# A change to a kernel

A Trainium2 kernel in Tile for eight cores. Each change is traced through the code before it is run; then its result is given, and at the end why.

## The inputs

From the reference program:

~~~python
kernel_name = 'mk_audio_tower_d1_tok_audfeat768_r4_4d8de6'
~~~

The reference program's inputs, by name, type and shape, before any split over the cores:

~~~text
x: bfloat16 [64, 125, 192]
L0_tok_w: bfloat16 [192, 192]
L0_attn_w_qkv: bfloat16 [192, 576]
L0_attn_b_qkv: bfloat16 [576]
L0_attn_w_l: bfloat16 [12, 12]
L0_attn_b_l: bfloat16 [12]
L0_attn_w_w: bfloat16 [12, 12]
L0_attn_b_w: bfloat16 [12]
L0_attn_w_proj: bfloat16 [192, 192]
L0_attn_b_proj: bfloat16 [192]
L0_ffn_gate_weight: bfloat16 [16, 192]
L0_ffn_Wg: bfloat16 [16, 768, 192]
L0_ffn_Wu: bfloat16 [16, 768, 192]
L0_ffn_Wd: bfloat16 [16, 192, 768]
L0_ffn_Ws_g: bfloat16 [384, 192]
L0_ffn_Ws_u: bfloat16 [384, 192]
L0_ffn_Ws_d: bfloat16 [192, 384]
~~~

## The kernel

This version passes the check below.

~~~python
import concourse.bass as bass
import concourse.tile as tile
from concourse import mybir
F32 = mybir.dt.float32
BF = mybir.dt.bfloat16
F16 = mybir.dt.float16
I32 = mybir.dt.int32
U32 = mybir.dt.uint32
ALU = mybir.AluOpType
ACTF = mybir.ActivationFunctionType
AX = mybir.AxisListType
AXES = ("core_a", "core_b", "hbm")
GROUPS = [list(range(8))]
P = 128
H = 12
C = 192
KC = 96
NV = 62
CAP = 496
SQ = 124
NT = 16
ITERS = 6
ND = 640
NTOK = 3968
def input_shard_spec():
    return {
        "x": (AXES, None, None),
        "L0_ffn_Wg": (AXES, None, None),
        "L0_ffn_Wu": (AXES, None, None),
        "L0_ffn_Wd": (AXES, None, None),
    }
def kernel(tc, ins, outs):
    nc = tc.nc
    pid = nc.partition_id()
    out = outs[0]
    x = ins["x"]
    from contextlib import ExitStack
    with ExitStack() as es:
        cst = es.enter_context(tc.tile_pool(name="cst", bufs=1))
        wk = es.enter_context(tc.tile_pool(name="wk", bufs=2))
        ps = es.enter_context(tc.tile_pool(name="ps", bufs=2, space=bass.MemoryType.PSUM))
        dr = es.enter_context(tc.tile_pool(name="dr", bufs=1, space=bass.MemoryType.DRAM))
        def mm(shape, dt=F32):
            return ps.tile(shape, dt, name="mm", tag="mm", bufs=2)
        def big(shape, dt=F32):
            return ps.tile(shape, dt, name="big", tag="big", bufs=2)
        def tpt(shape, dt=BF):
            return ps.tile(shape, dt, name="tp", tag="tp", bufs=2)
        pa = tc.alloc_tile_pool(name="pa", bufs=1)
        xw = pa.tile([P, 4, 2 * C], BF, name="xw")
        xr = x[:, 0:124, :].rearrange("(j b) (n i) c -> b n j (i c)", b=2, i=2)
        for b, eng in enumerate((nc.sync, nc.scalar)):
            eng.dma_start(out=xw[b * 64 : b * 64 + NV], in_=xr[b, 0:NV])
            eng.dma_start(out=xw[b * 64 + NV : b * 64 + 64], in_=xr[b, 0:2])
        wt = pa.tile([KC, 2, C], BF, name="wt")
        nc.sync.dma_start(out=wt[:], in_=ins["L0_tok_w"][:, :].rearrange("(k p) d -> p k d", p=KC))
        wqkv = pa.tile([KC + 1, 2, 3 * C], BF, name="wqkv")
        nc.scalar.dma_start(out=wqkv[0:KC], in_=ins["L0_attn_w_qkv"][:, :].rearrange("(k p) d -> p k d", p=KC))
        nc.scalar.dma_start(out=wqkv[KC : KC + 1, 1, :], in_=ins["L0_attn_b_qkv"][:].unsqueeze(0))
        wgn = cst.tile([P, 2, 6, C], BF, name="wgn")
        wun = cst.tile([P, 2, 6, C], BF, name="wun")
        wdn = cst.tile([KC, 2, 2, 768], BF, name="wdn")
        def load_expert(e):
            nc.sync.dma_start(out=wgn[:, e], in_=ins["L0_ffn_Wg"][e, :, :].rearrange("(p f) d -> p f d", p=P))
            nc.scalar.dma_start(out=wun[:, e], in_=ins["L0_ffn_Wu"][e, :, :].rearrange("(p f) d -> p f d", p=P))
            nc.sync.dma_start(out=wdn[:, e], in_=ins["L0_ffn_Wd"][e, :, :].rearrange("(k p) f -> p k f", p=KC))
        load_expert(0)
        wl = pa.tile([KC, 2, H], BF, name="wl")
        for k in range(2):
            nc.sync.dma_start(
                out=wl[:, k, :],
                in_=ins["L0_attn_w_l"][6 * k : 6 * k + 6, :].unsqueeze(1).to_broadcast([6, 16, H]),
            )
        ww0 = pa.tile([SQ, 7, H], BF, name="ww0")
        wwr = ins["L0_attn_w_w"][:, :].rearrange("(p i) h -> i p h", i=2)
        for i in range(2):
            nc.scalar.dma_start(
                out=ww0[i * NV : (i + 1) * NV, 0:6, :],
                in_=wwr[i].unsqueeze(0).to_broadcast([NV, 6, H]),
            )
        nc.scalar.dma_start(
            out=ww0[:, 6, :], in_=ins["L0_attn_b_w"][:].unsqueeze(0).to_broadcast([SQ, H])
        )
        load_expert(1)
        wproj = pa.tile([KC + 1, 2, C], BF, name="wproj")
        nc.sync.dma_start(out=wproj[0:KC], in_=ins["L0_attn_w_proj"][:, :].rearrange("(k p) d -> p k d", p=KC))
        nc.sync.dma_start(out=wproj[KC : KC + 1, 1, :], in_=ins["L0_attn_b_proj"][:].unsqueeze(0))
        gn = pa.tile([16, C], BF, name="gn")
        nc.sync.dma_start(out=gn[:], in_=ins["L0_ffn_gate_weight"][:, :])
        sgn = cst.tile([P, 3, C], BF, name="sgn")
        sun = cst.tile([P, 3, C], BF, name="sun")
        sdn = cst.tile([KC, 2, 384], BF, name="sdn")
        nc.sync.dma_start(out=sgn[:], in_=ins["L0_ffn_Ws_g"][:, :].rearrange("(p f) d -> p f d", p=P))
        nc.sync.dma_start(out=sun[:], in_=ins["L0_ffn_Ws_u"][:, :].rearrange("(p f) d -> p f d", p=P))
        nc.sync.dma_start(out=sdn[:], in_=ins["L0_ffn_Ws_d"][:, :].rearrange("(k p) f -> p k f", p=KC))
        idB = cst.tile([P, P], BF, name="idB")
        nc.gpsimd.memset(idB[:], 0.0)
        nc.gpsimd.affine_select(out=idB[:], in_=idB[:], compare_op=ALU.not_equal, fill=1.0,
                                base=0, pattern=[[-1, P]], channel_multiplier=1)
        mhalf = cst.tile([P, 4], F32, name="mhalf")
        nc.gpsimd.memset(mhalf[:], -0.5)
        def load_ffn(g, u, d, nf, nm):
            A = cst.tile([P, 2, nf * P], BF, name="wA" + nm)
            B = cst.tile([P, nf * P], BF, name="wB" + nm)
            D = cst.tile([P, nf, C], BF, name="wD" + nm)
            def down(t, a, c0, f):
                for k in range(2):
                    nc.tensor.transpose(t[:, a, c0 + k * KC : c0 + (k + 1) * KC], d[:, k, f::nf], idB[0:KC, 0:KC])
            def pairs(t, a, c0):
                for f in range(nf):
                    nc.tensor.transpose(t[0:64, a, c0 + f * P : c0 + (f + 1) * P], g[:, f, P:C], idB[:])
                    nc.tensor.transpose(t[64:128, a, c0 + f * P : c0 + (f + 1) * P], u[:, f, P:C], idB[:])
            t = big([P, 2, 1024], BF)
            if nf == 6:
                for a, w in enumerate((g, u)):
                    for f in range(nf):
                        nc.tensor.transpose(t[:, a, f * P : (f + 1) * P], w[:, f, 0:P], idB[:])
                nc.scalar.copy(A[:], t[:, :, 0:768])
                t = big([P, 2, 1024], BF)
                pairs(t, 0, 0)
                for f in range(5):
                    down(t, 1, f * C, f)
                down(t, 0, 768, 5)
                nc.scalar.copy(B[:], t[:, 0, 0:768])
                nc.scalar.copy(D[:, 0:5, :].rearrange("p f c -> p (f c)"), t[:, 1, 0:960])
                nc.scalar.copy(D[:, 5, :], t[:, 0, 768:960])
            else:
                for a, w in enumerate((g, u)):
                    for f in range(nf):
                        nc.tensor.transpose(t[:, 0, (a * nf + f) * P : (a * nf + f + 1) * P], w[:, f, 0:P], idB[:])
                pairs(t, 1, 0)
                for f in range(nf):
                    down(t, 1, 384 + f * C, f)
                nc.scalar.copy(A[:].rearrange("p a f -> p (a f)"), t[:, 0, 0:768])
                nc.scalar.copy(B[:], t[:, 1, 0:384])
                nc.scalar.copy(D[:].rearrange("p f c -> p (f c)"), t[:, 1, 384:960])
            return A, B, D
        diff = pa.tile([P, 4, C], BF, name="diff")
        nc.vector.tensor_tensor(diff[:], xw[:, :, 0:C], xw[:, :, C : 2 * C], op=ALU.subtract)
        ssum = pa.tile([P, 4, C], F32, name="ssum")
        nc.vector.tensor_tensor(ssum[:], xw[:, :, 0:C], xw[:, :, C : 2 * C], op=ALU.add)
        dT = pa.tile([KC, 2, 512], BF, name="dT")
        for k in range(2):
            t = tpt([KC, 512], BF)
            for j in range(4):
                nc.tensor.transpose(t[:, j * P : (j + 1) * P], diff[:, j, k * KC : (k + 1) * KC], idB[:])
            (nc.vector.tensor_copy if k == 0 else nc.scalar.copy)(dT[:, k, :], t[:])
        tw = pa.tile([P, 4, C], BF, name="tw")
        h2 = pa.tile([P, 4, C], F32, name="h2")
        for jj in range(2):
            m = mm([P, 2, C])
            for j2 in range(2):
                j = 2 * jj + j2
                for k in range(2):
                    nc.tensor.matmul(m[:, j2, :], dT[:, k, j * P : (j + 1) * P], wt[:, k, :], start=(k == 0), stop=(k == 1))
            nc.scalar.activation(tw[:, 2 * jj : 2 * jj + 2, :], m[:], ACTF.Tanh, scale=0.5)
            td = wk.tile([P, 2, C], F32, name="td")
            nc.vector.tensor_tensor(td[:], tw[:, 2 * jj : 2 * jj + 2, :], diff[:, 2 * jj : 2 * jj + 2, :], op=ALU.mult)
            nc.vector.tensor_tensor(h2[:, 2 * jj : 2 * jj + 2, :], td[:], ssum[:, 2 * jj : 2 * jj + 2, :], op=ALU.add)
        def layernorm(src, dst, eps, nm):
            st = wk.tile([P, 4, 6], F32, name="st")
            mv = wk.tile([P, 4, 2], F32, name="mv")
            rs = wk.tile([P, 4], F32, name="rs")
            ve = wk.tile([P, 4], F32, name="ve")
            for j in range(4):
                nc.vector.bn_stats(st[:, j, :], src[:, j, :])
                nc.vector.bn_aggr(mv[:, j, :], st[:, j, :])
            nc.vector.tensor_scalar(ve[:], mv[:, :, 1], eps, None, op0=ALU.add)
            nc.gpsimd.tensor_tensor(rs[:], ve[:], mhalf[:], op=ALU.pow)
            for j in range(4):
                nc.vector.tensor_scalar(dst[:, j, :], src[:, j, :], mv[:, j, 0:1], rs[:, j : j + 1], op0=ALU.subtract, op1=ALU.mult)
        def tokT(dst, src):
            for k in range(2):
                t = tpt([KC, 512], BF)
                for j in range(4):
                    nc.tensor.transpose(t[:, j * P : (j + 1) * P], src[:, j, k * KC : (k + 1) * KC], idB[:])
                (nc.vector.tensor_copy if k == 0 else nc.scalar.copy)(dst[0:KC, k, :], t[:])
        idF = cst.tile([P, P], F32, name="idF")
        nc.gpsimd.tensor_copy(idF[:], idB[:])
        idN = cst.tile([P, P], BF, name="idN")
        nc.gpsimd.tensor_scalar(idN[:], idB[:], -1.0, None, op0=ALU.mult)
        ones = cst.tile([P, P], BF, name="ones")
        nc.gpsimd.memset(ones[:], 1.0)
        pI = cst.tile([P, 1], I32, name="pI")
        nc.gpsimd.iota(pI[:], pattern=[[0, 1]], base=0, channel_multiplier=1)
        pF = cst.tile([P, 1], F32, name="pF")
        nc.vector.tensor_copy(pF[:], pI[:])
        n64 = cst.tile([P, 1], I32, name="n64")
        nc.vector.tensor_scalar(n64[:], pI[:], 63, None, op0=ALU.bitwise_and)
        tI = cst.tile([P, 1], I32, name="tI")
        nc.vector.tensor_scalar(tI[:], pI[:], 15, None, op0=ALU.bitwise_and)
        tF = cst.tile([P, 1], F32, name="tF")
        nc.vector.tensor_copy(tF[:], tI[:])
        io16 = cst.tile([P, NT], I32, name="io16")
        nc.gpsimd.iota(io16[:], pattern=[[1, NT]], base=0, channel_multiplier=0)
        tsel = cst.tile([P, NT], F16, name="tsel")
        nc.vector.tensor_scalar(tsel[:], io16[:], tF[:], None, op0=ALU.is_equal)
        aexp = cst.tile([P, P], F16, name="aexp")
        nc.gpsimd.memset(aexp[:], 0.0)
        nc.gpsimd.memset(aexp[0:64, 0:64], 1.0)
        nc.gpsimd.memset(aexp[64:128, 64:128], 1.0)
        ahalf = cst.tile([P, P], F16, name="ahalf")
        nc.gpsimd.tensor_scalar(ahalf[:], aexp[:], -0.5, None, op0=ALU.mult)
        rst = cst.tile([P, ITERS], F32, name="rst")
        for i in range(ITERS):
            nc.vector.tensor_scalar(rst[:, i : i + 1], tF[:], 2.0 / 16.0 ** (i + 1), None, op0=ALU.mult)
        onesF = cst.tile([P, P], F32, name="onesF")
        nc.gpsimd.memset(onesF[:], 1.0)
        pre = cst.tile([P, P], F16, name="pre")
        nc.gpsimd.memset(pre[:], 0.0)
        nc.gpsimd.affine_select(out=pre[:], in_=pre[:], compare_op=ALU.is_ge, fill=1.0,
                                base=0, pattern=[[-1, P]], channel_multiplier=1)
        nc.gpsimd.memset(pre[0:64, 64:128], 0.0)
        ioS = cst.tile([P, CAP], F16, name="ioS")
        nc.gpsimd.iota(ioS[:], pattern=[[1, CAP]], base=0, channel_multiplier=0,
                       allow_small_or_imprecise_dtypes=True)
        s1 = cst.tile([P, 4], F32, name="s1")
        nc.gpsimd.iota(s1[:], pattern=[[SQ, 4]], base=1, channel_multiplier=1,
                       allow_small_or_imprecise_dtypes=True)
        sel = cst.tile([16, 2, P], F32, name="sel")
        nc.gpsimd.memset(sel[:], 0.0)
        for a in range(2):
            nc.gpsimd.affine_select(out=sel[:, a, :], in_=sel[:, a, :], compare_op=ALU.not_equal, fill=1.0,
                                    base=a, pattern=[[2, 8], [0, 16]], channel_multiplier=-1)
        zer = cst.tile([P, 768], BF, name="zer")
        nc.gpsimd.memset(zer[:], 0.0)
        Y = nc.dram_tensor("Yacc", [NTOK, C], BF)
        nc.sync.dma_start(
            out=Y[:, :].rearrange("(r p j) c -> p r (j c)", r=8, p=SQ),
            in_=zer[0:SQ].unsqueeze(1).to_broadcast([SQ, 8, 768]),
        )
        xall = dr.tile([NTOK, C], BF, name="xall")
        W0 = load_ffn(wgn[:, 0], wun[:, 0], wdn[:, 0], 6, "0")
        xn = pa.tile([P, 4, C], BF, name="xn")
        layernorm(h2, xn, 4e-5, "a")
        xnT = pa.tile([KC + 1, 2, 512], BF, name="xnT")
        nc.gpsimd.memset(xnT[KC : KC + 1], 1.0)
        tokT(xnT, xn)
        xnD = pa.tile([KC + 1, 2, 8, 2, NV], BF, name="xnD")
        for k in range(2):
            for i in range(2):
                nc.gpsimd.tensor_copy(xnD[:, k, :, i, :], xnT[:, k, :].rearrange("p (b n) -> p b n", n=64)[:, :, 0:NV])
        qT = pa.tile([KC, 2, 512], BF, name="qT")
        kT = pa.tile([KC, 2, 512], BF, name="kT")
        for a in (0, 2, 1, 3):
            m = mm([KC, 512])
            for k in range(2):
                nc.tensor.matmul(m[:], wqkv[0 : KC + k, k, a * KC : (a + 1) * KC], xnT[0 : KC + k, k, :], start=(k == 0), stop=(k == 1))
            if a < 2:
                nc.vector.tensor_copy(qT[:, a, :], m[:])
            else:
                nc.scalar.copy(kT[:, a - 2, :], m[:])
        qs = pa.tile([KC, 2, H, 512], BF, name="qs")
        wlF = pa.tile([KC, 2, H], F32, name="wlF")
        nc.vector.tensor_scalar(wlF[:], wl[:], 0.25, None, op0=ALU.mult)
        for g in range(H):
            for k in range(2):
                if g in (2, 5, 8, 11):
                    nc.scalar.activation(qs[:, k, g, :], qT[:, k, :], ACTF.Copy, scale=wlF[:, k, g : g + 1])
                else:
                    nc.vector.tensor_scalar(qs[:, k, g, :], qT[:, k, :], wlF[:, k, g : g + 1], None, op0=ALU.mult)
        W1 = load_ffn(wgn[:, 1], wun[:, 1], wdn[:, 1], 6, "1")
        t = tpt([P, 32])
        nc.tensor.transpose(t[:, 0:16], gn[:, 0:P], idB[0:16, 0:16])
        nc.tensor.transpose(t[0:64, 16:32], gn[:, P:C], idB[0:16, 0:16])
        gT = cst.tile([P, 2, 16], BF, name="gT")
        nc.vector.tensor_copy(gT[:, 0], t[:, 0:16])
        nc.vector.tensor_copy(gT[0:64, 1], t[0:64, 16:32])
        ww = pa.tile([SQ, 7, H, 16], BF, name="ww")
        nc.gpsimd.tensor_copy(ww[:, 0:6], ww0[:, 0:6].unsqueeze(3).to_broadcast([SQ, 6, H, 16]))
        nc.gpsimd.tensor_scalar(ww[:, 6], ww0[:, 6].unsqueeze(2).to_broadcast([SQ, H, 16]), 0.5, None, op0=ALU.mult)
        oT = pa.tile([KC + 1, 2, 512], BF, name="oT")
        nc.gpsimd.memset(oT[KC : KC + 1], 1.0)
        h1 = cst.tile([P, 4, C], F32, name="h1")
        x2 = cst.tile([P, 4, C], BF, name="x2")
        x2AB = cst.tile([P, 2, 512], BF, name="x2AB")
        x2A = x2AB[:, 0, :]
        x2B = x2AB[:, 1, :]
        vvs = {}
        pts = {}
        obs = {}
        def values(j):
            for b in range(2):
                m = mm([SQ, C])
                for k in range(2):
                    nc.tensor.matmul(
                        m[:], xnD[0 : KC + k, k, 2 * j + b].rearrange("p i n -> p (i n)"),
                        wqkv[0 : KC + k, k, 2 * C : 3 * C], start=(k == 0), stop=(k == 1))
                v = wk.tile([SQ, C], BF, name="v", bufs=3)
                nc.scalar.copy(v[:], m[:])
                vv = wk.tile([SQ, 7, C], BF, name="vv", bufs=6)
                nc.vector.tensor_tensor(
                    vv[:], v[:].unsqueeze(1).to_broadcast([SQ, 7, C]),
                    ww[:].rearrange("p a h d -> p a (h d)"), op=ALU.mult)
                vvs[j, b] = vv
        def scores(j):
            S = big([P, 2, 512])
            for g in range(H):
                for b in range(2):
                    o = j * P + b * 64
                    for k in range(2):
                        nc.tensor.matmul(
                            S[b * 64 : b * 64 + 64, g // 6, (g % 6) * NV : (g % 6 + 1) * NV],
                            qs[:, k, g, o : o + 64], kT[:, k, o : o + NV],
                            start=(k == 0 and g % 6 == 0), stop=(k == 1), skip_group_check=True)
            mx = wk.tile([P, 2, 6], BF, name="mx")
            S4 = S[:, :, 0 : 6 * NV].rearrange("p a (g m) -> p a g m", m=NV)
            nc.vector.tensor_reduce(mx[:], S4, axis=AX.X, op=ALU.max)
            for a in range(2):
                nc.tensor.matmul(S[:, a, 0 : 6 * NV], idN[:], mx[:, a, :].unsqueeze(2).to_broadcast([P, 6, NV]),
                                 start=False, stop=True, skip_group_check=True)
            E = wk.tile([P, H, NV], BF, name="E")
            nc.scalar.activation(E[:].rearrange("p (a g) m -> p a (g m)", a=2), S[:, :, 0 : 6 * NV], ACTF.Exp)
            sm = wk.tile([P, H], F32, name="sm")
            nc.vector.tensor_reduce(sm[:], E[:], axis=AX.X, op=ALU.add)
            rc = wk.tile([P, H], F32, name="rc")
            nc.vector.reciprocal(rc[:], sm[:])
            Pn = wk.tile([P, H, NV], BF, name="Pn")
            nc.gpsimd.tensor_tensor(Pn[:], E[:], rc[:].unsqueeze(2).to_broadcast([P, H, NV]), op=ALU.mult)
            pts[j] = Pn
        def output(j):
            Pn = pts[j]
            t = tpt([SQ, 6, P], BF)
            for gp in range(6):
                nc.tensor.transpose(t[:, gp, :], Pn[:, 2 * gp : 2 * gp + 2, :].rearrange("p g m -> p (g m)"), idB[:])
            PT = wk.tile([SQ, 6, P], BF, name="PT")
            nc.scalar.copy(PT[:], t[:])
            m = mm([P, C])
            for gp in range(7):
                for b in range(2):
                    lhsT = PT[:, gp, b * 64 : b * 64 + 64] if gp < 6 else ones[0:SQ, 0:64]
                    nc.tensor.matmul(m[b * 64 : b * 64 + 64, :], lhsT, vvs[j, b][:, gp, :],
                                     start=(gp == 0), stop=(gp == 6), skip_group_check=True)
            ob = wk.tile([P, C], BF, name="ob")
            nc.scalar.copy(ob[:], m[:])
            obs[j] = ob
        def project(j):
            ob = obs[j]
            t = tpt([KC, 2, P], BF)
            for k in range(2):
                nc.tensor.transpose(t[:, k, :], ob[:, k * KC : (k + 1) * KC], idB[:])
            nc.scalar.copy(oT[0:KC, :, j * P : (j + 1) * P], t[:])
            m = mm([P, C])
            for k in range(2):
                nc.tensor.matmul(m[:], oT[0 : KC + k, k, j * P : (j + 1) * P], wproj[0 : KC + k, k, :], start=(k == 0), stop=(k == 1))
            nc.vector.scalar_tensor_tensor(h1[:, j, :], h2[:, j, :], 0.5, m[:], op0=ALU.mult, op1=ALU.add)
        def norm2(j):
            st = wk.tile([P, 6], F32, name="st2")
            mv = wk.tile([P, 2], F32, name="mv2")
            ve = wk.tile([P, 1], F32, name="ve2")
            rs = wk.tile([P, 1], F32, name="rs2")
            nc.vector.bn_stats(st[:], h1[:, j, :])
            nc.vector.bn_aggr(mv[:], st[:])
            nc.vector.tensor_scalar(ve[:], mv[:, 1:2], 1e-5, None, op0=ALU.add)
            nc.gpsimd.tensor_tensor(rs[:], ve[:], mhalf[:, 0:1], op=ALU.pow)
            nc.vector.tensor_scalar(x2[:, j, :], h1[:, j, :], mv[:, 0:1], rs[:], op0=ALU.subtract, op1=ALU.mult)
            t = tpt([P, 2, P], BF)
            nc.tensor.transpose(t[:, 0, :], x2[:, j, 0:P], idB[:])
            for a in range(2):
                nc.tensor.transpose(t[a * 64 : a * 64 + 64, 1, :], x2[:, j, P:C], idB[:])
            nc.vector.tensor_copy(x2AB[:, :, j * P : (j + 1) * P], t[:])
        stages = {"s": scores, "v": values, "o": output, "p": project, "n": norm2}
        for st in ("s0", "v0", "s1", "v1", "o0", "s2", "v2", "o1", "p0", "s3", "v3", "W", "o2", "p1", "n0", "o3", "p2", "n1", "p3", "n2", "n3"):
            if st == "W":
                WS = load_ffn(sgn, sun, sdn, 3, "s")
            else:
                stages[st[0]](int(st[1]))
        hp = ExitStack()
        hp.enter_context(tc.high_priority())
        m = mm([16, 512])
        for c0, c1 in ((0, 384), (384, 512)):
            nc.tensor.matmul(m[:, c0:c1], gT[:, 0, :], x2A[:, c0:c1], start=True, stop=False, skip_group_check=True)
            nc.tensor.matmul(m[:, c0:c1], gT[0:64, 1, :], x2B[0:64, c0:c1], start=False, stop=True, skip_group_check=True)
        scT = cst.tile([16, CAP], F32, name="scT")
        nc.scalar.activation(scT[:].rearrange("p (b n) -> p b n", n=NV),
                             m[:].rearrange("p (b n) -> p b n", n=64)[:, :, 0:NV], ACTF.Tanh, scale=0.5)
        scown = cst.tile([16, CAP], F32, name="scown")
        xall4 = xall[:, :].rearrange("(r j b n) c -> b r n j c", r=8, j=4, b=2)
        with tc.collective(replica_groups=GROUPS, shared_outs=[scown[:], xall[:, :]], sems=2) as cc:
            r0, r1 = cc.sems
            i0 = cc.remote_dma_broadcast_einops(scown[:], scT[:], remote_sem=r0, rearrange="R (S e) f -> S (e R) f")
            i1 = 0
            for b in range(2):
                i1 += cc.remote_dma_broadcast_einops(xall4[b], x2[b * 64 : b * 64 + NV], remote_sem=r1, repeat="R n j c -> S R n j c")
            cc.wait_inc(r0, i0, acquire=[scown[:]])
            cc.wait_inc(r1, i1, acquire=[xall[:, :]])
        rep = [tpt([P, 512], F32) for _ in range(2)]
        for a in (1, 0):
            nc.tensor.matmul(rep[a][:, 0:CAP], sel[:, a, :], scown[:], start=True, stop=True)
        sown = cst.tile([P, NV], F32, name="sown")
        nc.sync.dma_start(out=sown[:], in_=scown[:].rearrange("k (b n) -> k b n", n=NV))
        junk = cst.tile([P, CAP], BF, name="junk")
        junkA = cst.tile([P, CAP], BF, name="junkA")
        thr = wk.tile([P, 1], F32, name="thr")
        nc.vector.tensor_scalar(thr[:], rst[:, 0:1], -1.0, None, op0=ALU.add)
        L = wk.tile([P, 1], F32, name="L")
        nc.vector.memset(L[:], -1.0)
        for i in range(ITERS):
            step = 2.0 / 16.0 ** (i + 1)
            cnt = wk.tile([P, 1], F32, name="cnt")
            cntA = wk.tile([P, 1], F32, name="cntA")
            nc.vector.tensor_scalar(junk[:], rep[0][:, 0:CAP], thr[:], None, op0=ALU.is_ge, op1=ALU.add, accum_out=cnt[:])
            nc.scalar.activation(junkA[:], rep[1][:, 0:CAP], ACTF.Sign, bias=thr[:], scale=-1.0, accum_out=cntA[:])
            M = wk.tile([P, 1], F32, name="M")
            nc.vector.tensor_scalar(M[:], L[:], -step, None, op0=ALU.add)
            if i + 1 < ITERS:
                MR = wk.tile([P, 1], F32, name="MR")
                nc.vector.tensor_tensor(MR[:], M[:], rst[:, i + 1 : i + 2], op=ALU.add)
            dg = wk.tile([P, NT], F16, name="dg")
            nc.vector.tensor_scalar(dg[:], tsel[:], cnt[:], None, op0=ALU.mult)
            dgA = wk.tile([P, NT], F16, name="dgA")
            nc.scalar.activation(dgA[:], tsel[:], ACTF.Copy, scale=cntA[:])
            m = mm([P, NT])
            nc.tensor.matmul(m[:], aexp[:], dg[:], start=True, stop=False)
            nc.tensor.matmul(m[:], ahalf[:], dgA[:], start=False, stop=True)
            j16 = wk.tile([P, NT], F32, name="j16")
            kk = wk.tile([P, 1], F32, name="kk")
            nc.vector.tensor_scalar(j16[:], m[:], float(CAP - 2 * CAP), None, op0=ALU.is_ge, op1=ALU.add, accum_out=kk[:])
            if i + 1 < ITERS:
                thr = wk.tile([P, 1], F32, name="thr")
                nc.vector.tensor_scalar(thr[:], kk[:], step, MR[:], op0=ALU.mult, op1=ALU.add)
            L = wk.tile([P, 1], F32, name="L")
            nc.vector.tensor_scalar(L[:], kk[:], step, M[:], op0=ALU.mult, op1=ALU.add)
        mk = wk.tile([P, NV], F32, name="mk")
        nc.vector.tensor_scalar(mk[:], sown[:], L[:], None, op0=ALU.is_ge)
        cs = wk.tile([P, NV], F16, name="cs")
        nc.vector.tensor_tensor_scan(cs[:], onesF[:, 0:NV], mk[:], 0.0, op0=ALU.mult, op1=ALU.add)
        m = mm([P, 2])
        nc.tensor.matmul(m[:, 0:1], pre[:], cs[:, NV - 1 : NV], start=True, stop=True)
        base = wk.tile([P, 1], F32, name="base")
        nc.vector.tensor_copy(base[:], m[:, 0:1])
        end = wk.tile([P, 1], F32, name="end")
        nc.vector.tensor_tensor(end[:], base[:], cs[:, NV - 1 : NV], op=ALU.add)
        Db = wk.tile([P, CAP], F16, name="Db")
        nc.vector.tensor_scalar(Db[:], ioS[:], base[:], None, op0=ALU.is_ge)
        D = wk.tile([P, CAP], F16, name="D")
        dinst = nc.vector.scalar_tensor_tensor(D[:], ioS[:], end[:], Db[:], op0=ALU.is_lt, op1=ALU.mult)
        MX = wk.tile([P, NV + 1], F16, name="MX")
        nc.vector.tensor_scalar(MX[:, 0:NV], cs[:], base[:], None, op0=ALU.add)
        nc.vector.tensor_copy(MX[:, NV : NV + 1], n64[:])
        tid = cst.tile([SQ, 8], U32, name="tid")
        ms = []
        for e in range(2):
            m = mm([SQ, 4, NV + 1])
            for q in range(4):
                nc.tensor.matmul(m[:, q, :], D[e * 64 : e * 64 + 64, q * SQ : (q + 1) * SQ], MX[e * 64 : e * 64 + 64, :], start=True, stop=True)
            ms.append(m)
        for e in range(2):
            m = ms[e]
            lt = wk.tile([SQ, 4, NV], BF, name="lt")
            nc.vector.tensor_tensor(lt[:], m[:, :, 0:NV], s1[0:SQ, :].unsqueeze(2).to_broadcast([SQ, 4, NV]), op=ALU.is_lt)
            tsum = wk.tile([SQ, 4], F32, name="tsum")
            nc.vector.tensor_reduce(tsum[:], lt[:], axis=AX.X, op=ALU.add)
            nc.vector.scalar_tensor_tensor(tid[:, e * 4 : e * 4 + 4], m[:, :, NV], float(NV), tsum[:], op0=ALU.mult, op1=ALU.add)
        hp.close()
        SYNC = mybir.DependencyInfo(mybir.DependencyClass.Sync, mybir.DependencyReason.DATA)
        def ffn_up(hT, W, xA, xB, nf, c0, c1, after=None):
            A, B, _ = W
            n = c1 - c0
            for f in range(nf):
                G = big([P, 2, 512])
                for a in range(2):
                    w = nc.tensor.matmul(G[:, a, 0:n], A[:, a, f * P : (f + 1) * P], xA[:, c0:c1], start=True, stop=False)
                    if after is not None:
                        tc.add_manual_dep(w.ins, after.ins.name, SYNC, reason="leave the engines to the search")
                for a in range(2):
                    r = slice(a * 64, a * 64 + 64)
                    nc.tensor.matmul(G[:, a, 0:n], B[r, f * P : (f + 1) * P], xB[r, c0:c1], start=False, stop=True)
                s = wk.tile([P, 512], BF, name="sg")
                nc.scalar.activation(s[:, 0:n], G[:, 0, 0:n], ACTF.Silu)
                nc.vector.tensor_tensor(hT[:, f, c0:c1], s[:, 0:n], G[:, 1, 0:n], op=ALU.mult)
        sdT = WS[2]
        hsT = cst.tile([P, 3, 512], BF, name="hsT")
        ffn_up(hsT, WS, x2A, x2B, 3, 0, 512, after=dinst)
        hs = cst.tile([P, 4, C], BF, name="hs")
        for j in range(4):
            m = mm([P, C])
            for f in range(3):
                nc.tensor.matmul(m[:], hsT[:, f, j * P : (j + 1) * P], sdT[:, f, :], start=(f == 0), stop=(f == 2))
            nc.vector.tensor_tensor(hs[:, j, :], m[:], h1[:, j, :], op=ALU.add)
        Yown = Y[bass.ds(pid * CAP, CAP), :].rearrange("(j b n) c -> b n j c", b=2, n=NV)
        for b in range(2):
            nc.sync.dma_start(out=Yown[b], in_=hs[b * 64 : b * 64 + NV])
        pa.release()
        pb = es.enter_context(tc.tile_pool(name="pb", bufs=1, reuse_waits="tile"))
        gown = cst.tile([P, 2, 2], BF, name="gown")
        nc.vector.tensor_copy(gown[:, 0], gT[:, 0, bass.ds(pid * 2, 2)])
        nc.vector.tensor_copy(gown[0:64, 1], gT[0:64, 1, bass.ds(pid * 2, 2)])
        sca = []
        SYNC = mybir.DependencyInfo(mybir.DependencyClass.Sync, mybir.DependencyReason.DATA)
        for e in range(2):
            dw = (W0, W1)[e][2]
            xg = pb.tile([SQ, 4, C], BF, name=f"xg{e}")
            for q in range(4):
                nc.gpsimd.indirect_dma_start(
                    out=xg[:, q, :], out_offset=None, in_=xall[:, :],
                    in_offset=bass.IndirectOffsetOnAxis(ap=tid[:, e * 4 + q : e * 4 + q + 1], axis=0))
            xA = pb.tile([P, CAP], BF, name=f"xA{e}")
            xB = pb.tile([P, CAP], BF, name=f"xB{e}")
            hT = pb.tile([P, 6, CAP], BF, name=f"hT{e}")
            for q0, q1 in ((0, 2), (2, 4)) if e == 0 else ((0, 4),):
                c0, c1 = q0 * SQ, q1 * SQ
                tA = tpt([P, CAP], BF)
                tB = tpt([P, CAP], BF)
                for q in range(q0, q1):
                    o = (q - q0) * SQ
                    nc.tensor.transpose(tA[:, o : o + SQ], xg[:, q, 0:P], idB[0:SQ, 0:SQ])
                    for a in range(2):
                        nc.tensor.transpose(tB[a * 64 : a * 64 + 64, o : o + SQ], xg[:, q, P:C], idB[0:SQ, 0:SQ])
                nc.vector.tensor_copy(xA[:, c0:c1], tA[:, 0 : c1 - c0])
                nc.scalar.copy(xB[:, c0:c1], tB[:, 0 : c1 - c0])
                ffn_up(hT, (W0, W1)[e], xA, xB, 6, c0, c1)
            m = mm([SQ, 4])
            for q in range(4):
                nc.tensor.matmul(m[:, q : q + 1], xA[:, q * SQ : (q + 1) * SQ], gown[:, 0, e : e + 1], start=True, stop=False)
                nc.tensor.matmul(m[:, q : q + 1], xB[0:64, q * SQ : (q + 1) * SQ], gown[0:64, 1, e : e + 1], start=False, stop=True)
            ts = wk.tile([SQ, 4], F32, name="ts")
            nc.scalar.activation(ts[:], m[:], ACTF.Tanh, scale=0.5)
            sg = wk.tile([SQ, 4], F32, name="sgs")
            nc.vector.tensor_scalar(sg[:], ts[:], 0.5, 0.5, op0=ALU.mult, op1=ALU.add)
            yo = pb.tile([SQ, 4, C], BF, name=f"yo{e}")
            for q in range(4):
                m = mm([SQ, C])
                for f in range(6):
                    nc.tensor.matmul(m[:], hT[:, f, q * SQ : (q + 1) * SQ], dw[:, f, :], start=(f == 0), stop=(f == 5))
                nc.vector.tensor_scalar(yo[:, q, :], m[:], sg[:, q : q + 1], None, op0=ALU.mult)
                sca.append(nc.gpsimd.indirect_dma_start(
                    out=Y[:, :], out_offset=bass.IndirectOffsetOnAxis(ap=tid[:, e * 4 + q : e * 4 + q + 1], axis=0),
                    in_=yo[:, q, :], in_offset=None, compute_op=ALU.add))
                for o in range(len(sca) - 1):
                    if o // 4 == e:
                        tc.declare_no_dep(sca[-1].ins, sca[o].ins, reason="rows of one expert are distinct")
                    else:
                        tc.add_manual_dep(sca[-1].ins, sca[o].ins.name, SYNC, reason="the second expert adds after the first")
        fin = pb.tile([SQ, 768], BF, name="fin")
        with tc.collective(replica_groups=GROUPS, shared_ins=[Y[:, :]], shared_outs=[fin[:]], sems=1) as cc:
            (r0,) = cc.sems
            i0 = cc.remote_dma_broadcast_einops(
                fin[:], Y[:, :].rearrange("(r p j) c -> (r p) (j c)", r=8, p=SQ), remote_sem=r0,
                reduce="R (S p) f -> S p f", op=ALU.add)
            for o in sca:
                tc.add_manual_dep(cc.last_trigger.ins, o.ins.name, SYNC, reason="all rows are in")
            cc.wait_inc(r0, i0, acquire=[fin[:]], acquire_for_writing=[Y[:, :]])
        every = pb.tile([SQ, 8, 768], BF, name="every")
        with tc.collective(replica_groups=GROUPS, shared_outs=[every[:]], sems=1) as cc:
            (r0,) = cc.sems
            i0 = cc.remote_dma_broadcast_einops(every[:], fin[:], remote_sem=r0, repeat="R p f -> S p R f")
            cc.wait_inc(r0, i0, acquire=[every[:]])
        orr = out[:, :, :].rearrange("b n c -> (b n c)").rearrange("(r p f) -> p r f", r=8, p=SQ)
        for r in range(4):
            (nc.sync if r % 2 == 0 else nc.scalar).dma_start(out=orr[:, 2 * r : 2 * r + 2], in_=every[:, 2 * r : 2 * r + 2])
~~~

## The check

Each version is built for the chip and then run in the instruction-level simulator with its race detector on. The run must end, and the outputs must be finite and agree with the reference within bounds. A version can fail by a data race, a semaphore race, a deadlock, NaN or inf, wrong values, a read of memory that it has not written, or a refusal by the build. The simulator fills memory that was never written with NaN and refuses most reads of bytes that still belong to an earlier tile. Tile gives a tile its slot at its first write; tiles of one tag take their slots in the order in which the code first writes them, while other ready work may be reordered; a deadlock over slots is found when the kernel is built.

## Change 1, to the kernel above

~~~diff
--- before.py
+++ after.py
@@ -1,6 +1,7 @@
 import concourse.bass as bass
 import concourse.tile as tile
 from concourse import mybir
+from concourse.replica_groups import get_cc_xor_peer_info
 F32 = mybir.dt.float32
 BF = mybir.dt.bfloat16
 F16 = mybir.dt.float16
@@ -532,20 +533,46 @@
                         tc.declare_no_dep(sca[-1].ins, sca[o].ins, reason="rows of one expert are distinct")
                     else:
                         tc.add_manual_dep(sca[-1].ins, sca[o].ins.name, SYNC, reason="the second expert adds after the first")
-        fin = pb.tile([SQ, 768], BF, name="fin")
-        with tc.collective(replica_groups=GROUPS, shared_ins=[Y[:, :]], shared_outs=[fin[:]], sems=1) as cc:
-            (r0,) = cc.sems
-            i0 = cc.remote_dma_broadcast_einops(
-                fin[:], Y[:, :].rearrange("(r p j) c -> (r p) (j c)", r=8, p=SQ), remote_sem=r0,
-                reduce="R (S p) f -> S p f", op=ALU.add)
-            for o in sca:
-                tc.add_manual_dep(cc.last_trigger.ins, o.ins.name, SYNC, reason="all rows are in")
-            cc.wait_inc(r0, i0, acquire=[fin[:]], acquire_for_writing=[Y[:, :]])
-        every = pb.tile([SQ, 8, 768], BF, name="every")
-        with tc.collective(replica_groups=GROUPS, shared_outs=[every[:]], sems=1) as cc:
-            (r0,) = cc.sems
-            i0 = cc.remote_dma_broadcast_einops(every[:], fin[:], remote_sem=r0, repeat="R p f -> S p R f")
-            cc.wait_inc(r0, i0, acquire=[every[:]])
+        Yv = Y[:, :].rearrange("(r p j) c -> (r p) (j c)", r=8, p=SQ)
+        accs = [pb.tile([SQ, 8, 384], BF, name=f"acc{h}") for h in range(2)]
+        with tc.collective(replica_groups=GROUPS, shared_outs=[a[:] for a in accs], sems=2) as cc:
+            incs = []
+            for h in range(2):
+                incs.append(cc.remote_dma_broadcast_einops(
+                    accs[h][:], Yv[:, h * 384 : (h + 1) * 384], remote_sem=cc.sems[h], rearrange="R (S p) f -> S p R f"))
+                for o in sca:
+                    tc.add_manual_dep(cc.last_trigger.ins, o.ins.name, SYNC, reason="all rows are in")
+            for h in range(2):
+                cc.wait_inc(cc.sems[h], incs[h], acquire=[accs[h][:]])
         orr = out[:, :, :].rearrange("b n c -> (b n c)").rearrange("(r p f) -> p r f", r=8, p=SQ)
-        for r in range(4):
-            (nc.sync if r % 2 == 0 else nc.scalar).dma_start(out=orr[:, 2 * r : 2 * r + 2], in_=every[:, 2 * r : 2 * r + 2])
+        fins = []
+        for h in range(2):
+            G = mm([SQ, 384])
+            for r in range(8):
+                nc.tensor.matmul(G[:], idB[0:SQ, 0:SQ], accs[h][:, r, :], start=(r == 0), stop=(r == 7))
+            fin = pb.tile([SQ, 384], BF, name=f"fin{h}")
+            nc.vector.tensor_copy(fin[:, 0:192], G[:, 0:192])
+            nc.scalar.copy(fin[:, 192:384], G[:, 192:384])
+            nc.scalar.dma_start(out=orr[:, 0, h * 384 : (h + 1) * 384], in_=fin[:])
+            fins.append(fin)
+        every = [pb.tile([SQ, 8, 384], BF, name=f"every{h}") for h in range(2)]
+        with tc.collective(replica_groups=GROUPS, shared_outs=[a[:] for a in every], sems=2) as cc:
+            masks = {}
+            for arm in tc.SwitchCoreId([mybir.EngineType.Pool]):
+                rank = arm.logical % 8
+                if rank:
+                    peer = get_cc_xor_peer_info(arm.logical, rank, node_id_4=arm.node_id_4)
+                    for h in range(2):
+                        cc.remote_dma(every[h][:, rank, :], fins[h][:], remote_sem=cc.sems[h], pid=peer.peer_pid,
+                                      routing_id=peer.peer_routing_id, dma_engine_mask=peer.peer_dma_mask)
+                else:
+                    cc.wait_entry_barrier(synchronizes=[a[:] for a in every])
+                    inc = 0
+                    for r in range(1, 8):
+                        back = get_cc_xor_peer_info(arm.logical + r, r, node_id_4=arm.node_id_4)
+                        inc += bin(back.peer_dma_mask).count("1")
+                    for h in range(2):
+                        cc.wait_inc(cc.sems[h], inc, acquire=[every[h][:]])
+        for h in range(2):
+            for r0, r1, eng in ((1, 4, nc.sync), (4, 8, nc.scalar)):
+                eng.dma_start(out=orr[:, r0:r1, h * 384 : (h + 1) * 384], in_=every[h][:, r0:r1, :])
~~~

### Trace

1. The diff, hunk by hunk.
- Import: adds `get_cc_xor_peer_info`.
- Removed: the reducing collective (`fin` [124, 768], one semaphore, `shared_ins=[Y[:, :]]`, `acquire_for_writing=[Y[:, :]]`), the broadcast into `every` [124, 8, 768] with its wait on every core, and the four output DMAs.
- Added: `Yv`; `accs` (two [124, 8, 384] BF tiles in `pb`); a collective with two semaphores, a push per half and a wait per half.
- Added: per half a PSUM tile `G` of tag `mm`, eight identity matmuls, two copies into `fin{h}`, and a DMA to `orr[:, 0, ...]`.
- Added: two tiles `every{h}`, a collective with arms per core, `remote_dma` in seven arms, `wait_entry_barrier` and `wait_inc` in the other.
- Added: four output DMAs from `every[h][:, 1:4]` and `[:, 4:8]`.

2. Does the first collective put the right rows in `accs`? `Yv` has 8*124 = 992 rows of 768 elements. "R (S p) f -> S p R f" sends rows S*124 to S*124+123 of each core R to core S, at index R. For h=0 the columns are 0:384, for h=1 384:768. Core 0, index 3 holds core 3's partial of chunk 0; core 7, index 7 holds its own partial of chunk 7. All eight indices are filled, and the matmuls read r = 0..7. The layout is complete.

3. Are all scatter-adds in `Y` before it is read? `sca` holds eight scatters. Both trips of `for h in range(2)` run `tc.add_manual_dep(cc.last_trigger.ins, o.ins.name, SYNC, ...)` over all eight, so the trigger of each half waits for them. The Trainium skill (DMA: Bandwidth & Descriptors) says that the order between DMAs comes from a completion semaphore, and a Sync edge supplies one. The removed `acquire_for_writing` guarded later writes to `Y`; none follows. The removed `shared_ins` went with a reduce over the peers' `Y`; now each core pushes its own. This closes.

4. Can the two halves' semaphores be confused? Half 0 increments `cc.sems[0]` and half 1 `cc.sems[1]`, each with its own count in `incs[h]` and its own acquire. No wait can be met by the other half's increments.

5. PSUM. `G` is 384*4 = 1536 bytes, one bank, under a tag of two slots. The tags use mm 2, big 4 and tp 2 banks, eight in all, unchanged. The eight matmuls have K=124, M=124, N=384; start falls on r=0, stop on r=7. idB selects rows exactly, so `G` is the fp32 sum of eight bf16 partials. Can the VectorE and ScalarE copies collide? They read columns 0:192 and 192:384 of one bank, which the Trainium skill (PSUM) calls a collision even at disjoint columns if simultaneous. Tile serialises two engines on the same bank of one tensor, so it closes. The operands are legal: PSUM sources, SBUF bf16 results.

6. Space. `pb` loses 1536 + 12288 bytes and gains 12288 + 1536 + 12288, a growth of 12288 bytes per partition. Its total is about 48 KiB, and the released `pa` held about 60 KiB (`qs` alone 24576). Far from the limit.

7. The arms of the last collective. `rank = arm.logical % 8`. By the name and by the receiver's loop (`arm.logical + r` with mask `r` is called `back`), the peer of core 3 with mask 3 is 3 xor 3 = 0; of core 1, 1 xor 1 = 0; of core 7, 7 xor 7 = 0. Each nonzero core therefore sends `fins[h]` to core 0 only, at index `rank`. Core 0 gets indices 1..7 for both halves. Its wait adds the bits of seven masks, once per half, on that half's semaphore, which matches one send per half per peer. Index 0 is not sent and not read: core 0's own chunk goes out from `fin`. Core 0's whole output is right.

8. Can a sender write before core 0 owns `every`? Core 0 calls `wait_entry_barrier` explicitly; whether `remote_dma` waits for the ready signal itself is in lines left out. No fault rests on that.

9. What do cores 1 to 7 hold in `every`? No core sends to them: the only call is `cc.remote_dma(every[h][:, rank, :], fins[h][:], ... pid=peer.peer_pid ...)`, and each peer is core 0. They run no `wait_inc` in their arm. Yet the last loop stands outside the arms: `eng.dma_start(out=orr[:, r0:r1, h * 384 : (h + 1) * 384], in_=every[h][:, r0:r1, :])` runs on every core. On core 3 the first such DMA reads `every0[:, 1:4, :]`, which no instruction on core 3 or on a peer has written. `every{h}` comes from `pb`, opened after `pa.release()`, so its bytes may be NaN fill or contents of an older tile such as `qs`. The check refuses the latter and calls either an unwritten read.

10. What of `orr[:, 0]` on those cores? `fin` on core 3 is chunk 3, and it is stored as chunk 0. In the old code `every[:, r]` was filled on each core for r = 0..7, so each core wrote a full, right output. Now seven of eight cores write a misplaced chunk 0 and seven chunks of bytes that were not received. Does it matter if only core 0's output is compared? Then the values would agree, and only the unwritten reads of step 9 would remain. Which cores the check compares is not in the printed lines. The design, a clean gather at core 0, suggests an author who counts on core 0 alone.

11. Weighing. The sums, the semaphores of the first exchange, PSUM and space hold, and core 0 is right. The finding is that cores 1 to 7 read `every0` and `every1` without any writer, on every schedule. That read is met before any comparison of outputs; if it is tolerated, NaN or wrong chunks reach only outputs that may or may not be compared. The forecast is a failure as a read of unwritten memory, with real doubt left by the possibility that only core 0 counts.

Verdict before the run: it reads memory that it has not written, or goes out of bounds (chance of passing: 40 in 100).

### Result

The version read memory that it had not written, or went out of bounds.

~~~text
concourse.bass_interp.WorkerFailure: Worker process crashed during simulation: 2 (exit code 1), 5 (exit code 1), 7 (exit code 1), 8 (exit code 1)
Worker 2 raised RuntimeError: Attempt to read data for sbuf tensor every0_1568 (id: 252) accessed memory that's potentially conflicting with
- qs_354 (line 254, id: 59)
(The other workers' errors are in this exception's `raised`, and on stderr.)
~~~

## Trying a fix

Step 9 found it: `every0_1568` (id 252) is its `every0`, and `qs_354` (line 254, id 59) its `qs`. The repair must fill `every` on each core; a broadcast also mends step 10's misplaced chunk 0, which moving the reads into core 0's arm would leave wrong elsewhere.

~~~diff
--- before.py
+++ after.py
@@ -554,25 +554,14 @@
             nc.vector.tensor_copy(fin[:, 0:192], G[:, 0:192])
             nc.scalar.copy(fin[:, 192:384], G[:, 192:384])
-            nc.scalar.dma_start(out=orr[:, 0, h * 384 : (h + 1) * 384], in_=fin[:])
             fins.append(fin)
         every = [pb.tile([SQ, 8, 384], BF, name=f"every{h}") for h in range(2)]
         with tc.collective(replica_groups=GROUPS, shared_outs=[a[:] for a in every], sems=2) as cc:
-            masks = {}
-            for arm in tc.SwitchCoreId([mybir.EngineType.Pool]):
-                rank = arm.logical % 8
-                if rank:
-                    peer = get_cc_xor_peer_info(arm.logical, rank, node_id_4=arm.node_id_4)
-                    for h in range(2):
-                        cc.remote_dma(every[h][:, rank, :], fins[h][:], remote_sem=cc.sems[h], pid=peer.peer_pid,
-                                      routing_id=peer.peer_routing_id, dma_engine_mask=peer.peer_dma_mask)
-                else:
-                    cc.wait_entry_barrier(synchronizes=[a[:] for a in every])
-                    inc = 0
-                    for r in range(1, 8):
-                        back = get_cc_xor_peer_info(arm.logical + r, r, node_id_4=arm.node_id_4)
-                        inc += bin(back.peer_dma_mask).count("1")
-                    for h in range(2):
-                        cc.wait_inc(cc.sems[h], inc, acquire=[every[h][:]])
+            incs = []
+            for h in range(2):
+                incs.append(cc.remote_dma_broadcast_einops(
+                    every[h][:], fins[h][:], remote_sem=cc.sems[h], repeat="R p f -> S p R f"))
+            for h in range(2):
+                cc.wait_inc(cc.sems[h], incs[h], acquire=[every[h][:]])
         for h in range(2):
-            for r0, r1, eng in ((1, 4, nc.sync), (4, 8, nc.scalar)):
+            for r0, r1, eng in ((0, 4, nc.sync), (4, 8, nc.scalar)):
                 eng.dma_start(out=orr[:, r0:r1, h * 384 : (h + 1) * 384], in_=every[h][:, r0:r1, :])
~~~

Each core now receives eight slices per half, and the output DMAs wait for that half's 16 increments before reading indices 0 to 7. The broadcast form is the removed code's, now on two semaphores as in the first exchange. Space is unchanged. The remaining risk is a fault in the first exchange or a value error in the identity-matrix sum that the crash hid; both look sound, so a pass is expected. Chance of passing: 86 in 100.

The patched version passed the check.

The run confirms that a broadcast gives the output reads a writer on each core; it was not run on a chip. The fault is cured, but the gather to core 0 and the early store of each core's own chunk are given up. "must fill `every` on each core" holds only if each core's output has to be right, which the printed lines leave open. The three places changed in the patch's one hunk ran together, so none is proven alone. `masks` went with them; the added import is now unused.

## Why change 1 failed

The rule is the check's: it refuses most reads of bytes that still belong to an earlier tile, the output DMA's here among them. The wait in the arm of rank 0 does not stop that read elsewhere. As called here, `cc.wait_inc` only announces a count for later accesses, and on a core whose arm announced less, the join after the arms makes up the difference. Before the change, the broadcast wrote all eight indices of `every` on each core, and a wait announced there held the output DMAs.

On a chip the failing read would return stale bytes into those cores' own outputs; core 0's data does not depend on it. Not run there.

The trace in hindsight. The forecast was right, and step 9 decided it; it even named `qs` as the possible earlier owner. Step 6's "about 48 KiB" for `pb` was given without an addition; the tiles add up to 48128 bytes, and the growth of 12288 recounts correctly. Step 7 inferred the xor peer from a helper whose body is not printed; the failing run fits it. Step 8 left the barrier's lines open, and the patched version, which has no explicit barrier call, does not settle them. Step 10's doubt, whether only core 0 is compared, stays open too: the patched version gives each core all eight chunks, so its pass fits either answer. Step 11 was wrong to let that doubt weigh on the forecast: the check refuses the read on the core that makes it, before any outputs are compared.

To carry over. When an all-core broadcast becomes a gather to one core, check that each read of the receive buffer outside the core arms still has a writer on every core that executes it.
